# A change to a kernel

A Trainium2 kernel in Tile for eight cores. Each change is traced through the code before it is run; then its result is given, and at the end why.

## The inputs

From the reference program:

~~~python
kernel_name = 'mk_conv_attn_hybrid_d2_conv_nchw384_r2_3d1904'
~~~

The reference program's inputs, by name, type and shape, before any split over the cores:

~~~text
x: bfloat16 [16, 192, 32, 32]
L0_conv_ln_g: bfloat16 [192, 32, 32]
L0_conv_ln_b: bfloat16 [192, 32, 32]
L0_conv_wq_p: bfloat16 [8, 24, 24]
L0_conv_bq_p: bfloat16 [8, 24]
L0_conv_wq_d: bfloat16 [192, 1, 3, 3]
L0_conv_bq_d: bfloat16 [192]
L0_conv_wk_p: bfloat16 [8, 24, 24]
L0_conv_bk_p: bfloat16 [8, 24]
L0_conv_wk_d: bfloat16 [192, 1, 3, 3]
L0_conv_bk_d: bfloat16 [192]
L0_conv_wv_p: bfloat16 [8, 24, 24]
L0_conv_bv_p: bfloat16 [8, 24]
L0_conv_wv_d: bfloat16 [192, 1, 3, 3]
L0_conv_bv_d: bfloat16 [192]
L0_conv_alpha: bfloat16 [8]
L0_conv_w_f: bfloat16 [192, 192]
L0_conv_b_f: bfloat16 [192]
L1_attn_W_qkv: bfloat16 [576, 192]
L1_attn_W_proj: bfloat16 [192, 192]
L1_attn_b_proj: bfloat16 [192]
L1_ffn_gate_w: bfloat16 [192, 4]
L1_ffn_gate_b: bfloat16 [4]
L1_ffn_w1: bfloat16 [4, 192, 768]
L1_ffn_b1: bfloat16 [4, 768]
L1_ffn_w2: bfloat16 [4, 768, 192]
L1_ffn_b2: bfloat16 [4, 192]
~~~

## The kernel

This version passes the check below. Parts that the changes do not touch are left out, as marked.

~~~python
import numpy as np
import ml_dtypes
import concourse.bass as bass
import concourse.tile as tile
from concourse import mybir
from concourse.libnrt import PhysicalAddress
from concourse.kernels.custom_comms.operand import get_peer_info
F32 = mybir.dt.float32
BF = mybir.dt.bfloat16
ACT = mybir.ActivationFunctionType
OP = mybir.AluOpType
AX = mybir.AxisListType
NI = 2
THRESH = 6143.5
SC = 32 ** -0.5
ALL = ("core_a", "core_b", "hbm")
def input_shard_spec():
    return {"x": (ALL, None, None, None)}
def logical_to_pa(arm, rank):
    want = arm.logical - arm.logical % 8 + rank
    for pnc in range(8):
        pa = PhysicalAddress(arm.pa.node_id, arm.pa.rid, pnc)
        if pa.to_logical() == want:
            return pa
    raise AssertionError("rank not on this chip")
def kernel(tc, ins, outs):
    nc = tc.nc
    ins = {k: v[tuple(slice(None) for _ in v.shape)] for k, v in ins.items()}
    out = outs[0][:, :, :, :]
    V = nc.vector
    S = nc.scalar
    G = nc.gpsimd
    PE = nc.tensor
    pid = nc.sync.partition_id()
    scratch = nc.dram_tensor("gather_scratch", [16, 192, 1024], BF)
# ... lines 36 to 42 left out
    with st:
        const = st.enter_context(tc.sbuf_pool(name="const", bufs=1))
        work = st.enter_context(tc.sbuf_pool(name="work", bufs=2))
        small = st.enter_context(tc.sbuf_pool(name="small", bufs=2))
        st2 = ExitStack()
        persist = st.enter_context(tc.sbuf_pool(name="persist", bufs=1))
        xs1p = st.enter_context(tc.sbuf_pool(name="xs1p", bufs=1))
        setup = st2.enter_context(tc.sbuf_pool(name="setup", bufs=1))
        st.enter_context(tc.manual_schedule(engines={mybir.EngineType.PE, mybir.EngineType.Activation, mybir.EngineType.SP, mybir.EngineType.Pool}))
        ps = st.enter_context(tc.psum_pool(name="ps", bufs=4))
        ps2 = st.enter_context(tc.psum_pool(name="ps2", bufs=2))
        def pa(shape, dt=F32):
            t = ps.tile([128, 512], F32, tag="a", name="pa")
            return t
        xin = ins["x"]
        def cview(t):
            return t.rearrange("(k j p) a b -> k p j (a b)", j=4, k=2)
        eps = const.tile([128, 1], F32, name="eps")
        V.memset(eps[:], 1e-5)
        S.preload_act_table_set("natural_log_exp_and_others")
        xraw = [setup.tile([96, 2, 1024], BF, name=f"xraw{b}") for b in range(NI)]
        gsb = setup.tile([96, 2, 1024], BF, name="gsb")
        bsb = setup.tile([96, 2, 1024], BF, name="bsb")
        natw = setup.tile([96, 3, 2, 25], BF, name="natw")
        wdn = setup.tile([96, 3, 2, 9], BF, name="wdn")
        bdn = setup.tile([96, 3, 2], BF, name="bdn")
# ... lines 69 to 78 left out
        wqn = setup.tile([96, 6, 192], BF, name="wqn")
        nc.sync.dma_start(out=wqn[:], in_=ins["L1_attn_W_qkv"].rearrange("(h f) c -> f h c", f=96))
        wpn = setup.tile([96, 2, 192], BF, name="wpn")
        nc.sync.dma_start(out=wpn[:], in_=ins["L1_attn_W_proj"].rearrange("(j p) f -> p j f", p=96))
        wfn = setup.tile([96, 2, 8, 32], BF, name="wfn")
# ... lines 84 to 86 left out
        bpj = setup.tile([96, 2], BF, name="bpj")
        nc.sync.dma_start(out=bpj[:], in_=ins["L1_attn_b_proj"].rearrange("(j p) -> p j", p=96))
        bpr = setup.tile([97, 192], BF, name="bpr")
        nc.sync.dma_start(out=bpr[96:97, :], in_=ins["L1_attn_b_proj"].unsqueeze(0))
        alf = setup.tile([128, 8], BF, name="alf")
        nc.sync.dma_start(out=alf[:], in_=ins["L0_conv_alpha"].partition_broadcast(128))
        resw = const.tile([97, 2, 96], BF, name="resw")
# ... lines 94 to 96 left out
        ident = const.tile([128, 128], BF, name="ident")
        G.memset(ident[:], 1.0)
        G.affine_select(out=ident[:], in_=ident[:], pattern=[[-1, 128]], compare_op=OP.is_equal, fill=0.0, base=0, channel_multiplier=1)
        avg = const.tile([96, 96], F32, name="avg")
        V.memset(avg[:], 1.0 / 96.0)
        wqk = const.tile([128, 8, 3, 64], BF, name="wqk")
        wv = const.tile([128, 8, 3, 32], BF, name="wv")
        G.memset(wqk[:].bitcast(F32), 0.0)
        G.memset(wv[:].bitcast(F32), 0.0)
        wA = setup.tile([96, 3, 2, 9, 32], BF, name="wA")
# ... lines 107 to 109 left out
        for b in range(NI):
            xs.append((xs1p if b else setup).tile([128, 8, 34 * 32], BF, name=f"xs{b}"))
            xc.append(persist.tile([100, 2, 1024], BF, name=f"xc{b}"))
# ... lines 113 to 118 left out
        def image_ln_gen(b):
            st6 = small.tile([96, 4, 6], F32, name="st6")
            for k in range(4):
                V.bn_stats(out=st6[:, k, :], in_=xraw[b][:, k // 2, (k % 2) * 512:(k % 2) * 512 + 512])
            mv = small.tile([96, 2], F32, name="mv")
            V.bn_aggr(out=mv[:], in_=st6[:])
            me = small.tile([96, 2], F32, name="me")
            V.tensor_copy(me[:, 0:1], mv[:, 0:1])
            V.scalar_tensor_tensor(out=me[:, 1:2], in0=mv[:, 0:1], scalar=mv[:, 0:1], in1=mv[:, 1:2], op0=OP.mult, op1=OP.add)
            p = pa(None)
            PE.matmul(p[0:96, 0:2], lhsT=avg[:], rhs=me[:], start=True, stop=True)
            mg = small.tile([96, 2], F32, name="mg")
            V.tensor_copy(mg[:], p[0:96, 0:2])
            var = small.tile([96, 1], F32, name="var")
            V.scalar_tensor_tensor(out=var[:], in0=mg[:, 0:1], scalar=mg[:, 0:1], in1=mg[:, 1:2], op0=OP.mult, op1=OP.subtract)
            rs = small.tile([96, 1], F32, name="rs")
            S.activation(var[:], var[:], ACT.Ln, scale=-1.0, bias=eps[0:96])
            S.activation(rs[:], var[:], ACT.Exp, scale=-0.5)
            nm = small.tile([96, 1], F32, name="nm")
# ... lines 138 to 158 left out
        for w in (2, 0, 1):
# ... lines 160 to 162 left out
            p = ps.tile([128, 1024], BF, tag="a", name="p")
# ... lines 164 to 172 left out
        bmask = const.tile([128, 4, 32], F32, name="bmask")
# ... lines 174 to 177 left out
        ral = const.tile([128, 2], F32, name="ral")
        for j in range(4):
            V.reciprocal(ral[32 * j:32 * j + 32, :], alf[32 * j:32 * j + 32].rearrange("p (k j) -> p j k", j=4)[:, j])
        w1 = const.tile([97, 2, 4, 768], BF, name="w1")
# ... lines 182 to 184 left out
        w2 = const.tile([128, 4, 6, 192], BF, name="w2")
        nc.sync.dma_start(out=w2[:], in_=ins["L1_ffn_w2"].rearrange("e (k p) d -> p e k d", p=128))
        gw = const.tile([97, 2, 4], BF, name="gw")
        nc.sync.dma_start(out=gw[0:96], in_=ins["L1_ffn_gate_w"].rearrange("(j p) e -> p j e", p=96))
        nc.sync.dma_start(out=gw[96:97, 0], in_=ins["L1_ffn_gate_b"].unsqueeze(0))
        b2r = persist.tile([32, 192], BF, name="b2r")
        nc.sync.dma_start(out=b2r[:], in_=ins["L1_ffn_b2"].unsqueeze(0).to_broadcast([8, 4, 192]))
        b2b = const.tile([32, 8, 192], BF, name="b2b")
        G.affine_select(out=b2b[:], in_=b2r[:].unsqueeze(1).to_broadcast([32, 8, 192]), pattern=[[-4, 8], [0, 192]], compare_op=OP.is_ge, fill=0.0, base=0, channel_multiplier=1)
        G.affine_select(out=b2b[:], in_=b2b[:], pattern=[[4, 8], [0, 192]], compare_op=OP.is_ge, fill=0.0, base=3, channel_multiplier=-1)
        wfT = const.tile([128, 2, 192], BF, name="wfT")
        wT = const.tile([96, 2, 3, 6, 32], BF, name="wT")
        w2T = const.tile([97, 2, 192], BF, name="w2T")
        def weight_prep():
            for k in range(2):
                p = ps.tile([128, 1024], BF, tag="a", name="p")
# ... lines 201 to 204 left out
            for ch in range(2):
                p = ps.tile([128, 1024], BF, tag="a", name="p")
# ... lines 207 to 211 left out
            wpT = setup.tile([96, 2, 192], BF, name="wpT")
            p = ps.tile([128, 1024], BF, tag="a", name="p")
# ... lines 214 to 217 left out
            yield
            p = pa(None)
            for f in range(2):
                for m in range(2):
                    PE.matmul(p[0:96, f * 192:f * 192 + 192], lhsT=wpn[:, m, f * 96:f * 96 + 96], rhs=wpT[:, m, :], start=(m == 0), stop=(m == 1), skip_group_check=True)
            S.copy(w2T[0:96], p[0:96, 0:384].rearrange("p (m c) -> p m c", m=2))
            p = pa(None)
            for m in range(2):
                PE.matmul(p[96:97, 0:192], lhsT=bpj[:, m:m + 1], rhs=wpT[:, m, :], start=(m == 0), stop=(m == 1), skip_group_check=True)
            V.tensor_tensor(out=w2T[96:97, 0, :], in0=p[96:97, 0:192], in1=bpr[96:97, :], op=OP.add)
            yield
        RS = [const.tile([128, 8, 6], F32, name=f"rs{b}") for b in range(NI)]
        ones = const.tile([128, 1], F32, name="ones")
        V.memset(ones[:], 1.0)
        GE = [mybir.EngineType.PE, mybir.EngineType.Activation, mybir.EngineType.DVE, mybir.EngineType.Pool, mybir.EngineType.SP]
        osb = const.tile([96, NI, 2, 1024], BF, name="osb")
# ... lines 234 to 236 left out
        TT = [None, None]
        QKV = [None, None]
        AN = [None, None]
        UT = [work.tile([97, 2, 1024], BF, name=f"uT{b}", bufs=1) for b in range(NI)]
        AT = work.tile([97, 2, 1024], BF, name="aT", bufs=1)
        VA = [work.tile([128, 8, 6, 33], BF, name=f"va{b}", bufs=1) for b in range(NI)]
# ... lines 243 to 246 left out
        GATE = [None, None]
        def conv_gen(b):
            qk = work.tile([128, 8, 512], BF, name="qk", bufs=1)
            vs = work.tile([128, 2, 1024], BF, name="vs", bufs=2)
            conv[b] = (qk, vs)
            def v_part():
                for k in range(2):
                    for half in range(2):
                        p = pa(None)
                        for dy in range(3):
                            c = (16 * half + dy) * 32
                            for i in range(4):
                                PE.matmul(p[32 * i:32 * i + 32, :], lhsT=wv[:, 4 * k + i, dy, :], rhs=xs[b][:, 4 * k + i, c:c + 512],
                                          start=(dy == 0), stop=(dy == 2), skip_group_check=True)
                        (S.copy if half and not b else V.tensor_copy)(vs[:, k, half * 512:half * 512 + 512], p[:, :])
                        yield
            def qk_part():
                for tt in range(8):
                    p = pa(None)
                    for h in range(8):
                        ov = p[:, :].rearrange("p (w h d) -> p h w d", w=2, h=8)[:, h]
# ... lines 268 to 271 left out
                        if h == 3:
                            yield
                    (S.copy if tt % 2 and not b else V.tensor_copy)(qk[:, tt, :], p[:, :])
                    yield
            parts = (v_part, qk_part) if b == 0 else (qk_part, v_part)
            for part in parts:
                yield from part()
        def chan_attn_gen(b):
            qk, vs = conv[b]
            pl = pa(None)
            for k in range(2):
                for tt in range(8):
                    PE.matmul(pl[:, k * 128:k * 128 + 128], lhsT=qk[:, tt, 256 + k * 128:384 + k * 128], rhs=qk[:, tt, k * 128:k * 128 + 128],
                              start=(k == 0 and tt == 0), stop=(tt == 7), skip_group_check=True)
            lg = small.tile([128, 2, 128], F32, name="lg", bufs=1)
            for k in range(2):
                V.scalar_tensor_tensor(out=lg[:, k, :], in0=pl[:, k * 128:k * 128 + 128], scalar=ral[:, k:k + 1], in1=bmask[:].rearrange("p j d -> p (j d)"), op0=OP.mult, op1=OP.add)
            mx = small.tile([128, 2], F32, name="mx")
            V.tensor_reduce(out=mx[:], in_=lg[:], axis=AX.X, op=OP.max)
            V.tensor_scalar(out=mx[:], in0=mx[:], scalar1=-1.0, scalar2=None, op0=OP.mult)
            sm = small.tile([128, 2], F32, name="sm")
# ... lines 293 to 295 left out
            at = small.tile([128, 2, 128], BF, name="at", bufs=1)
            V.tensor_tensor(out=at[:], in0=lg[:], in1=sm[:].unsqueeze(2).to_broadcast([128, 2, 128]), op=OP.mult)
            yield
            p = ps.tile([128, 1024], BF, tag="a", name="p")
            for k in range(2):
                PE.transpose(p[:, k * 128:k * 128 + 128], at[:, k, :], ident[:])
            abd = small.tile([128, 2, 128], BF, name="abd", bufs=1)
            V.tensor_copy(abd[:], p[:, 0:256].rearrange("p (k c) -> p k c", k=2))
            yield
            pm = pa(None)
            for k in range(2):
                PE.matmul(pm[:, k * 192:k * 192 + 192], lhsT=abd[:, k, :], rhs=wfT[:, k, :], start=(k == 0), stop=True, skip_group_check=True)
            mt = small.tile([128, 2, 192], BF, name="mt")
            V.tensor_copy(mt[:], pm[:, 0:384].rearrange("p (k c) -> p k c", k=2))
            yield
            t1 = work.tile([128, 8, 192], F32, name="t1", bufs=2)
            t1s[b] = t1
            for tp in range(4):
                p = pa(None)
                for u in range(2):
                    c = (2 * tp + u) * 128
                    for k in range(2):
                        PE.matmul(p[:, u * 192 + k * 96:u * 192 + k * 96 + 96], lhsT=xc[b][0:97, k, c:c + 128], rhs=resw[:, k, :],
                                  start=(u == 0 and k == 0), stop=False, skip_group_check=True)
                    for k in range(2):
                        PE.matmul(p[:, u * 192:u * 192 + 192], lhsT=vs[:, k, c:c + 128], rhs=mt[:, k, :], start=False, stop=(k == 1), skip_group_check=True)
                (V.tensor_copy if b else S.copy)(t1[:, 2 * tp:2 * tp + 2, :], p[:, 0:384].rearrange("p (t c) -> p t c", t=2))
                yield
        def token_ln_gen(src, dst, split):
            tn = work.tile([128, 8, 192], BF, name="tn", bufs=1)
            for half in range(2):
                h0 = 4 * half
                s6 = small.tile([128, 4, 6], F32, name="s6")
                m2 = small.tile([128, 4, 2], F32, name="m2")
# ... lines 330 to 332 left out
                r8 = small.tile([128, 4], F32, name="r8")
                S.activation(r8[:], m2[:, :, 1], ACT.Ln, bias=eps[:])
                S.activation(r8[:], r8[:], ACT.Exp, scale=-0.5)
                n8 = small.tile([128, 4], F32, name="n8")
# ... lines 337 to 344 left out
        def to_channels(tn, dst, halves=(0, 1)):
            for half in halves:
                pp = ps.tile([128, 1024], BF, tag="a", name="p")
                for q in range(4):
                    for ch in range(2):
                        PE.transpose(pp[0:96, ch * 512 + q * 128:ch * 512 + q * 128 + 128], tn[:, half * 4 + q, ch * 96:ch * 96 + 96], ident[:])
                V.tensor_copy(dst[0:96, :, half * 512:half * 512 + 512], pp[0:96, :].rearrange("p (c t) -> p c t", c=2))
                yield
        def qkv_gen(b):
            tT = work.tile([97, 2, 1024], BF, name="tT", bufs=1)
            yield from token_ln_gen(t1s[b], tT, b == 0)
            qT = work.tile([128, 2, 1024], BF, name="qT", bufs=2)
            kT = work.tile([128, 2, 1024], BF, name="kT", bufs=2)
            va = VA[b]
            an = work.tile([128, 8, 192], BF, name=f"an{b}", bufs=1)
            AN[b] = an
            QKV[b] = (qT, kT, va)
            for g in range(2):
                for half in range(2):
                    for w, dst in ((0, kT), (1, qT)):
                        n = 128 if g == 0 else 64
                        p = pa(None)
                        for ch in range(2):
                            PE.matmul(p[0:n, :], lhsT=wT[:, ch, w, 4 * g:4 * g + n // 32, :], rhs=tT[0:96, ch, half * 512:half * 512 + 512], start=(ch == 0), stop=(ch == 1))
                        (S.copy if w and not b else V.tensor_copy)(dst[0:n, g, half * 512:half * 512 + 512], p[0:n, :])
                        yield
            for tp in range(4):
                p = pa(None)
                for u in range(2):
                    tt = 2 * tp + u
# ... lines 375 to 377 left out
                yield
        off = [sum(1024 - 128 * z for z in range(kt)) for kt in range(9)]
        PT = {}
        late = []
        def score_gen(b, pr):
            qT, kT, va = QKV[b]
            if not late:
                st2.close()
                late.append(st.enter_context(tc.sbuf_pool(name="late", bufs=1, reuse_waits="tile")))
            pT = late[0].tile([128, 2, off[8]], BF, name="pT", bufs=2)
            PT[b, pr] = pT
            for kt in range(8):
                L = 1024 - 128 * kt
                for q0 in range(0, L, 512):
                    n = min(512, L - q0)
                    p2 = ps2.tile([128, 2, 512], F32, tag="s", name="p2")
                    for u in range(2):
                        h = 2 * pr + u
                        g, i = h // 4, h % 4
                        PE.matmul(p2[:, u, 0:n], lhsT=kT[32 * i:32 * i + 32, g, kt * 128:kt * 128 + 128],
                                  rhs=qT[32 * i:32 * i + 32, g, kt * 128 + q0:kt * 128 + q0 + n], start=True, stop=True)
                    S.activation(pT[:, :, off[kt] + q0:off[kt] + q0 + n], p2[:, :, 0:n], ACT.Exp, scale=SC)
                    if q0 == 0:
                        dg = pT[:, :, off[kt]:off[kt] + 128]
                        G.affine_select(out=dg, in_=dg, pattern=[[0, 2], [1, 128]], compare_op=OP.is_ge, fill=0.0, base=0, channel_multiplier=-1)
                    yield
        def pv_gen(b, pr):
            qT, kT, va = QKV[b]
            pT = PT[b, pr]
            anv = AN[b][:].rearrange("p t (h d) -> p t h d", d=32)
            for qh in range(2):
                p = pa(None)
                pvw = p[:, 0:264].rearrange("p (t u d) -> p t u d", t=4, u=2)
                for q in range(4):
                    qt = 4 * qh + q
                    for u in range(2):
                        for kt in range(qt + 1):
                            o = off[kt] + (qt - kt) * 128
                            PE.matmul(pvw[:, q, u, :], lhsT=pT[:, u, o:o + 128], rhs=va[:, kt, 2 * pr + u, :],
                                      start=(q == 0 and u == 0 and kt == 0), stop=(kt == qt), skip_group_check=True)
                    if q < 3:
                        yield
                rsum = RS[b][:, 4 * qh:4 * qh + 4, 2 * pr:2 * pr + 2]
                V.reciprocal(rsum, pvw[:, :, :, 32])
                V.tensor_tensor(out=anv[:, 4 * qh:4 * qh + 4, 2 * pr:2 * pr + 2, :], in0=pvw[:, :, :, 0:32],
                                in1=rsum.unsqueeze(3).to_broadcast([128, 4, 2, 32]), op=OP.mult)
                yield
        def guard_gen(b):
            ok = small.tile([128, 8, 6], F32, name="ok", bufs=1)
            cnt = small.tile([128, 1], F32, name="cnt", bufs=1)
            V.tensor_scalar(out=ok[:], in0=RS[b][:], scalar1=1e-30, scalar2=None, op0=OP.is_ge)
            V.scalar_tensor_tensor(out=ok[:], in0=RS[b][:], scalar=1e30, in1=ok[:], op0=OP.is_le, op1=OP.mult)
            V.tensor_reduce(out=cnt[:], in_=ok[:].rearrange("p t h -> p (t h)"), axis=AX.X, op=OP.add)
            yield
            p = pa(None)
            PE.matmul(p[0:1, 0:1], lhsT=cnt[:], rhs=ones[:], start=True, stop=True)
            flag = small.tile([1, 1], mybir.dt.int32, name="flag", bufs=2)
            V.tensor_scalar(out=flag[:], in0=p[0:1, 0:1], scalar1=THRESH, scalar2=None, op0=OP.is_lt)
            yield
            fv = nc.values_load(flag[0:1, 0:1], engines=GE, min_val=0, max_val=1)
            with tc.If(fv > 0, preferred_fallthrough_block=False):
                exact_attention(b)
            yield
        def exact_attention(b):
            qT, kT, va = QKV[b]
            an = AN[b]
            pool = late[0].tile([128, off[8] * 2], BF, name="pT", bufs=2)
            wide = pool[:, 0:1920]
            row = pool[:, 1920:3968].bitcast(F32)
            prow = pool[:, 3968:4992]
            pcol = pool[:, 4992:6016]
            qb = pool[:, 6016:6272].rearrange("p (g c) -> p g c", g=2)
            G.memset(wide, 0.0)
            G.affine_select(out=wide, in_=wide, pattern=[[-1, 1920]], compare_op=OP.is_ge, fill=-3.0e38, base=896, channel_multiplier=1)
            rst = late[0].tile([128, 3], F32, name="rst", bufs=1)
            with tc.For_i(0, 8, 1) as qt:
                V.tensor_copy(qb[:, 0, :], qT[:, 0, bass.ds(qt * 128, 128)])
                V.tensor_copy(qb[0:64, 1, :], qT[0:64, 1, bass.ds(qt * 128, 128)])
                for h in range(6):
                    g, i = h // 4, h % 4
                    p2 = ps2.tile([128, 2, 512], F32, tag="s", name="p2")
                    for u in range(2):
                        PE.matmul(p2[:, u, :], lhsT=qb[32 * i:32 * i + 32, g, :], rhs=kT[32 * i:32 * i + 32, g, u * 512:u * 512 + 512], start=True, stop=True)
                    V.tensor_tensor(out=row, in0=p2[:].rearrange("p u n -> p (u n)"), in1=wide[:, bass.ds(896 - qt * 128, 1024)], op=OP.add)
                    V.tensor_reduce(out=rst[:, 0:1], in_=row, axis=AX.X, op=OP.max)
                    V.tensor_scalar(out=rst[:, 0:1], in0=rst[:, 0:1], scalar1=-SC, scalar2=None, op0=OP.mult)
                    S.activation(prow, row, ACT.Exp, scale=SC, bias=rst[:, 0:1], accum_out=rst[:, 1:2])
                    V.reciprocal(rst[:, 2:3], rst[:, 1:2])
                    pt = ps.tile([128, 1024], BF, tag="a", name="p")
                    for kt in range(8):
                        PE.transpose(pt[:, kt * 128:kt * 128 + 128], prow[:, kt * 128:kt * 128 + 128], ident[:])
                    V.tensor_copy(pcol, pt[:])
                    po = pa(None)
                    for kt in range(8):
                        PE.matmul(po[:, 0:32], lhsT=pcol[:, kt * 128:kt * 128 + 128], rhs=va[:, kt, h, 0:32], start=(kt == 0), stop=(kt == 7))
                    V.tensor_scalar(out=an[:, bass.ds(qt, 1), h * 32:h * 32 + 32].rearrange("p o d -> p (o d)"), in0=po[:, 0:32], scalar1=rst[:, 2:3], scalar2=None, op0=OP.mult)
        def proj_gen(b):
            t1 = t1s[b]
            aT = AT
            yield from to_channels(AN[b], aT)
            for tp in range(4):
                p = pa(None)
                for u in range(2):
                    tt = 2 * tp + u
                    for ch in range(2):
                        n = 97 if ch == 0 else 96
                        PE.matmul(p[:, u * 192:u * 192 + 192], lhsT=aT[0:n, ch, tt * 128:tt * 128 + 128], rhs=w2T[0:n, ch, :], start=(u == 0 and ch == 0), stop=(ch == 1), skip_group_check=True)
                V.tensor_tensor(out=t1[:, 2 * tp:2 * tp + 2, :], in0=p[:, 0:384].rearrange("p (t c) -> p t c", t=2), in1=t1[:, 2 * tp:2 * tp + 2, :], op=OP.add)
                yield
        def gate_gen(b):
            t2 = t1s[b]
            uT = UT[b]
            yield from token_ln_gen(t2, uT, False)
            pg = pa(None)
            for tt in range(8):
                for ch in range(2):
                    n = 97 if ch == 0 else 96
                    PE.matmul(pg[:, tt * 4:tt * 4 + 4], lhsT=uT[0:n, ch, tt * 128:tt * 128 + 128], rhs=gw[0:n, ch, :], start=(tt == 0 and ch == 0), stop=(ch == 1), skip_group_check=True)
            sc = small.tile([128, 8, 4], F32, name="sc")
            GATE[b] = sc
            gm = small.tile([128, 8], F32, name="gm")
            pgv = pg[:, 0:32].rearrange("p (t e) -> p t e", e=4)
            V.tensor_reduce(out=gm[:], in_=pgv, axis=AX.X, op=OP.max)
            V.tensor_tensor(out=sc[:], in0=pgv, in1=gm[:].unsqueeze(2).to_broadcast([128, 8, 4]), op=OP.subtract)
            S.activation(sc[:], sc[:], ACT.Exp)
            V.tensor_reduce(out=gm[:], in_=sc[:], axis=AX.X, op=OP.add)
            V.reciprocal(gm[:], gm[:])
            V.tensor_tensor(out=sc[:], in0=sc[:], in1=gm[:].unsqueeze(2).to_broadcast([128, 8, 4]), op=OP.mult)
            wn = small.tile([128, 8, 4], F32, name="wn")
            cm = small.tile([128, 8, 3], F32, name="cm")
            V.memset(wn[:], 0.0)
            for d in range(1, 4):
                m = 4 - d
                V.tensor_tensor(out=cm[:, :, 0:m], in0=sc[:, :, 0:m], in1=sc[:, :, d:4], op=OP.is_ge)
                V.tensor_tensor(out=wn[:, :, 0:m], in0=wn[:, :, 0:m], in1=cm[:, :, 0:m], op=OP.add)
                V.tensor_scalar(out=cm[:, :, 0:m], in0=cm[:, :, 0:m], scalar1=-1.0, scalar2=1.0, op0=OP.mult, op1=OP.add)
                V.tensor_tensor(out=wn[:, :, d:4], in0=wn[:, :, d:4], in1=cm[:, :, 0:m], op=OP.add)
            V.scalar_tensor_tensor(out=sc[:], in0=wn[:], scalar=1.5, in1=sc[:], op0=OP.is_gt, op1=OP.mult)
            V.tensor_reduce(out=gm[:], in_=sc[:], axis=AX.X, op=OP.add)
            V.tensor_scalar(out=gm[:], in0=gm[:], scalar1=1e-9, scalar2=None, op0=OP.add)
            V.reciprocal(gm[:], gm[:])
            V.tensor_tensor(out=sc[:], in0=sc[:], in1=gm[:].unsqueeze(2).to_broadcast([128, 8, 4]), op=OP.mult)
            scb = small.tile([128, 32], BF, name="scb")
            V.tensor_copy(scb[:], sc[:].rearrange("p t e -> p (t e)"))
            yield
        def bias_gen(b):
            t2 = t1s[b]
            scb = small.tile([128, 32], BF, name="scb")
            V.tensor_copy(scb[:], GATE[b][:].rearrange("p t e -> p (t e)"))
            pgt = ps.tile([128, 1024], BF, tag="a", name="p")
            PE.transpose(pgt[0:32, 0:128], scb[:], ident[:])
            gT = small.tile([32, 128], BF, name="gT")
            V.tensor_copy(gT[:], pgt[0:32, 0:128])
            yield
            for tp in range(4):
                p = pa(None)
                for u in range(2):
                    PE.matmul(p[:, u * 192:u * 192 + 192], lhsT=gT[:], rhs=b2b[:, 2 * tp + u, :], start=(u == 0), stop=True, skip_group_check=True)
                V.tensor_tensor(out=t2[:, 2 * tp:2 * tp + 2, :], in0=p[:, 0:384].rearrange("p (t c) -> p t c", t=2), in1=t2[:, 2 * tp:2 * tp + 2, :], op=OP.add)
                yield
        HT = {}
        YB = {}
        def w1_gen(b, half, e):
            hT = late[0].tile([128, 6, 512], BF, name="hT", bufs=3)
            HT[b, half, e] = hT
            uT = UT[b]
            for kp in range(3):
                p2 = ps2.tile([128, 2, 512], F32, tag="s", name="p2")
                for u in range(2):
                    k = 2 * kp + u
                    for ch in range(2):
                        n = 97 if ch == 0 else 96
                        PE.matmul(p2[:, u, :], lhsT=w1[0:n, ch, e, k * 128:k * 128 + 128], rhs=uT[0:n, ch, half * 512:half * 512 + 512], start=(ch == 0), stop=(ch == 1))
                S.activation(hT[:, 2 * kp:2 * kp + 2, :], p2[:], ACT.Gelu)
                yield
        def w2_gen(b, half, e):
# ... lines 554 to 556 left out
            if e == 0:
                YB[b, half] = late[0].tile([128, 4, 192], BF, name="yb", bufs=2)
            yb = YB[b, half]
            for qp in range(2):
                p = pa(None)
                for u in range(2):
                    q = 2 * qp + u
                    for k in range(6):
                        PE.matmul(p[:, u * 192:u * 192 + 192], lhsT=hT[:, k, q * 128:q * 128 + 128], rhs=w2[:, e, k, :], start=(u == 0 and k == 0), stop=(k == 5), skip_group_check=True)
                    if u == 0:
                        yield
# ... lines 568 to 573 left out
        def out_gen(b, half):
            yb = YB[b, half]
            pp = ps.tile([128, 1024], BF, tag="a", name="p")
            for q in range(4):
                for ch in range(2):
                    PE.transpose(pp[0:96, ch * 512 + q * 128:ch * 512 + q * 128 + 128], yb[:, q, ch * 96:ch * 96 + 96], ident[:])
            V.tensor_copy(osb[:, b, :, half * 512:half * 512 + 512], pp[0:96, :].rearrange("p (c t) -> p c t", c=2))
            gather(b, half * 512, 512)
            yield
        def gather(b, c0, n):
            for ch in range(2):
                nc.sync.dma_start(out=out[b, ch * 96:ch * 96 + 96].rearrange("c i j -> c (i j)")[:, c0:c0 + n], in_=osb[:, b, ch, c0:c0 + n])
            with tc.collective(replica_groups=[list(range(8))], shared_outs=[scratch[:]], sems=1, alternate_barrier_sems=True) as cc:
                for arm in tc.SwitchCoreId([mybir.EngineType.Pool]):
                    r = arm.logical % 8
                    if r != 0:
                        pa0 = logical_to_pa(arm, 0)
                        info = get_peer_info(arm.pa, pa0)
                        for ch in range(2):
                            cc.remote_dma(scratch[2 * r + b, ch * 96:ch * 96 + 96, c0:c0 + n], osb[:, b, ch, c0:c0 + n], remote_sem=cc.sems[0],
                                          pid=info.peer_pid, routing_id=info.peer_routing_id, dma_engine_mask=info.peer_dma_mask)
                    else:
# ... lines 596 to 598 left out
                        for rr in range(1, 8):
                            pr_ = logical_to_pa(arm, rr)
                            inc += 2 * bin(get_peer_info(pr_, arm.pa).peer_dma_mask).count("1")
                        cc.wait_inc(cc.sems[0], inc, acquire=[view])
                        ov = out[2:16].rearrange("(r b) c i j -> b r c (i j)", b=2)[b, :, :, c0:c0 + n]
                        nc.gpsimd.dma_start(out=ov, in_=view)
        clock = {"P": 16.0, "A": 18.0, "V": 19.0, "G": 22.0, "D": 16.0}
        table = ["E"]
        slots = {"a": [16.0] * 4, "s": [16.0] * 2}
        done = {}
        HOP = 0.06
        class Stream:
            def __init__(self, name, gen, specs, prio):
                self.name, self.gen, self.specs, self.prio = name, gen, specs, prio
                self.i = 0
                self.held = None
            def start(self):
                spec = self.specs[self.i]
                t = clock["P"] if spec.get("pe", 0) else 0.0
                for k in spec.get("needs", ()):
                    if k not in done:
                        return None
                    t = max(t, done[k])
                if spec.get("chain", True) and self.i and spec.get("after", True):
                    t = max(t, done[self.name, self.i - 1])
                if spec.get("acq"):
                    t = max(t, min(slots[spec["acq"]]))
                return t
            def emit(self):
                spec = self.specs[self.i]
                t = self.start()
                if spec.get("acq"):
                    pool = slots[spec["acq"]]
                    self.held = (pool, pool.index(min(pool)))
                    pool[self.held[1]] = 1e9
                if spec.get("pe", 0):
                    t += spec["pe"]
                    clock["P"] = t
                for eng, dur, *tab in spec.get("post", ()):
                    u = max(t + HOP, clock[eng])
                    if tab and tab[0] != table[0]:
                        table[0] = tab[0]
                        u += 1.3
                    t = u + dur
                    clock[eng] = t
                if spec.get("rel"):
                    pool, k = self.held
                    pool[k] = t
                done[self.name, self.i] = t
                self.i += 1
                if spec.get("key"):
                    done[spec["key"]] = t
                if next(self.gen, "end") == "end":
                    assert self.i >= len(self.specs), self.name
                if self.i == len(self.specs):
                    done[self.name] = t
                    assert next(self.gen, "end") == "end", self.name
        def plan(streams):
            while True:
                best = None
                for sm in streams:
                    if sm.i == len(sm.specs):
                        continue
                    t = sm.start()
                    if t is None:
                        continue
                    k = (max(t - clock["P"], 0.12), sm.prio)
                    if best is None or k < best[0]:
                        best = (k, sm)
                if best is None:
                    break
                LOG.append((best[1].name, best[1].i, best[1].start(), clock["P"]))
                best[1].emit()
                LOG[-1] += (clock["P"], done[best[1].name, best[1].i - 1])
            assert all(sm.i == len(sm.specs) for sm in streams), [(sm.name, sm.i) for sm in streams if sm.i < len(sm.specs)]
        def lazy(f, *a):
            yield from f(*a)
        streams = []
        LOG = []
        def add(name, gen, specs, prio):
            streams.append(Stream(name, gen, specs, prio))
        done["x0"] = 26.6
        add("ln1", image_ln_gen(1), [
            dict(pe=0.1, post=[("V", 2.6), ("A", 0.5, "E")], needs=["x0"]),
            dict(post=[("V", 1.7), ("D", 2.4), ("G", 1.0)]),
            dict(post=[("V", 1.7), ("D", 2.4), ("G", 1.0)], key="x1")], 0)
        add("wp", weight_prep(), [
            dict(pe=0.3, post=[("A", 0.5)], acq="a", rel=1), dict(pe=0.5, post=[("A", 1.1)], acq="a", rel=1),
            dict(pe=0.2, post=[("A", 0.4)], acq="a", rel=1), dict(pe=0.5, post=[("A", 0.6)], acq="a", rel=1)], 4)
        def att(b):
            o = 1 - b
            vq = [dict(pe=0.85, post=[("A" if not b and i % 2 else "V", 0.6)], acq="a", rel=1, after=False, needs=[f"x{b}"]) for i in range(4)]
            qq = []
            for i in range(8):
                qq.append(dict(pe=0.45, acq="a", after=False, needs=[f"x{b}"] + (["ca0a"] if b else [])))
                qq.append(dict(pe=0.45, rel=1, after=False, post=[("A" if not b and i % 2 else "V", 0.6)]))
            cv = vq + qq if b == 0 else qq + vq
            cv[-1]["key"] = f"conv{b}"
            add(f"cv{b}", conv_gen(b), cv, 0 if b == 0 else 5)
            add(f"ca{b}", lazy(chan_attn_gen, b), [
                dict(pe=1.0, post=[("V", 1.0), ("A", 0.8, "E"), ("V", 0.5)], acq="a", rel=1, key=f"ca{b}a", needs=[f"conv{b}"] + (["ca0"] if b else [])),
                dict(pe=0.15, post=[("V", 0.25)], acq="a", rel=1),
                dict(pe=0.3, post=[("V", 0.5)], acq="a", rel=1, needs=["wp"])]
                + [dict(pe=0.5, post=[("V" if b else "A", 0.5)], acq="a", rel=1, after=(i == 0), key=f"t1{b}{i}") for i in range(4)], 1 if b == 0 else 5)
            ln = []
            for h in range(2):
                ln.append(dict(post=[("V", 1.5), ("A", 0.4, "E"), ("V", 0.8 if b == 0 else 1.3)], after=False, needs=[f"t1{b}{2 * h + 1}"] + (["qkv0", "ga0"] if b else [])))
                ln.append(dict(pe=0.6, post=[("V", 0.6)], acq="a", rel=1, key=f"tT{b}{h}"))
            kq = []
            for g in range(2):
                for h in range(2):
                    for w in range(2):
                        kq.append(dict(pe=0.55, post=[("A" if w and not b else "V", 0.6)], acq="a", rel=1, after=False, key=f"kq{b}{g}{h}{w}", needs=[f"tT{b}{h}"]))
            vv = [dict(pe=0.45, post=[("V", 0.5)], acq="a", rel=1, after=False, key=f"va{b}{i}") for i in range(4)]
            add(f"qkv{b}", lazy(qkv_gen, b), ln + kq + vv, 1 if b == 0 else 5)
            prev2 = {(0, 0): [], (0, 1): [], (0, 2): ["pv00"], (1, 0): ["pv01"], (1, 1): ["pv02"], (1, 2): ["pv10"]}
            for pr in range(3):
                st_ = []
                kt_last = {}
                for kt in range(8):
                    L = 1024 - 128 * kt
                    for q0 in range(0, L, 512):
                        n = min(512, L - q0)
                        nd = [f"kq{b}{pr // 2}{h}{w}" for h in range(2) for w in range(2)] + ["wp", "cv0", "ca0"]
                        if kt == 0 and q0 == 0:
                            nd = nd + prev2[b, pr] + ([f"sc{b}{pr - 1}"] if pr else (["sc02"] if b else []))
                        kt_last[kt] = len(st_)
                        st_.append(dict(pe=0.1 + n / 1700.0, post=[("A", 0.19 + 2 * n / 1430.0, "E")], acq="s", rel=1, after=False, needs=nd))
                add(f"sc{b}{pr}", lazy(score_gen, b, pr), st_, 2)
                pv_ = []
                for qh in range(2):
                    for q in range(4):
                        kt = 4 * qh + q
                        d = dict(pe=0.03 * 2 * (kt + 1), after=False, needs=[(f"sc{b}{pr}", kt_last[kt]), f"va{b}{kt // 2}"] + ([f"pv{b}{pr - 1}"] if pr and kt == 0 else []))
                        if q == 0:
                            d["acq"] = "a"
                        if q == 3:
                            d["rel"] = 1
                            d["post"] = [("V", 0.6)]
                        pv_.append(d)
                add(f"pv{b}{pr}", lazy(pv_gen, b, pr), pv_, 4 if (b, pr) == (0, 0) else 6)
            add(f"gd{b}", lazy(guard_gen, b), [
                dict(post=[("V", 0.4)], needs=[f"pv{b}2"]), dict(pe=0.1, post=[("V", 0.2)], acq="a", rel=1), dict(pe=0.4, post=[("V", 0.1)], extra=1.5)], 3)
            pj = [dict(pe=0.45, post=[("V", 0.6)], acq="a", rel=1, needs=[f"gd{b}"], key=f"aT{b}0"), dict(pe=0.45, post=[("V", 0.6)], acq="a", rel=1, after=False, key=f"aT{b}1")]
            pj += [dict(pe=0.45, post=[("V", 0.5)], acq="a", rel=1, after=False, needs=[f"aT{b}{i // 2}"], key=f"t2{b}{i}") for i in range(4)]
            add(f"pj{b}", lazy(proj_gen, b), pj, 3)
            ga = []
            for h in range(2):
                ga.append(dict(post=[("V", 1.5), ("A", 0.4, "E"), ("V", 1.3)], after=False, needs=[f"t2{b}{2 * h + 1}"] + (["qkv1"] if b else [])))
                ga.append(dict(pe=0.6, post=[("V", 0.6)], acq="a", rel=1, key=f"uT{b}{h}"))
            ga.append(dict(pe=0.3, post=[("V", 0.3), ("A", 0.3, "E"), ("V", 2.5)], acq="a", rel=1))
            add(f"ga{b}", lazy(gate_gen, b), ga, 3)
            add(f"bi{b}", lazy(bias_gen, b), [dict(pe=0.1, post=[("V", 0.2)], acq="a", rel=1, needs=[f"ga{b}"])]
                + [dict(pe=0.2, post=[("V", 0.5)], acq="a", rel=1, after=(i == 0)) for i in range(4)], 7)
        att(0)
        att(1)
        units = [(b, h, e) for b in range(NI) for h in range(2) for e in range(4)]
        for n_, (b, h, e) in enumerate(units):
            nm = f"{b}{h}{e}"
            p1 = f"w1{units[n_ - 1][0]}{units[n_ - 1][1]}{units[n_ - 1][2]}" if n_ else None
            p2_ = f"w2{units[n_ - 1][0]}{units[n_ - 1][1]}{units[n_ - 1][2]}" if n_ else None
            w1n = [f"uT{b}{h}"] + ([p1] if p1 else ["sc12"]) + (["w2%d%d%d" % units[n_ - 3]] if n_ >= 3 else [])
            add(f"w1{nm}", lazy(w1_gen, b, h, e), [dict(pe=1.07, post=[("A", 0.92, "L")], acq="s", rel=1, after=False, needs=w1n) for _ in range(3)], 8)
            w2n = [f"w1{nm}", f"ga{b}", f"bi{b}"] + ([p2_] if p2_ else [])
            w2s = []
            for qp in range(2):
                w2s.append(dict(pe=0.6, acq="a", after=False, needs=w2n))
                w2s.append(dict(pe=0.6, rel=1, after=False, post=[("V", 0.6)]))
            add(f"w2{nm}", lazy(w2_gen, b, h, e), w2s, 9)
            if e == 3:
                add(f"ou{b}{h}", lazy(out_gen, b, h), [dict(pe=0.5, post=[("V", 0.6)], acq="a", rel=1, needs=[f"w2{nm}"])], 7)
        plan(streams)
        print("PLAN", clock)
        for x in LOG:
            print("LOG %s.%d start %.2f pe0 %.2f pe1 %.2f done %.2f" % x)
~~~

## The check

Each version is built for the chip and then run in the instruction-level simulator with its race detector on. The run must end, and the outputs must be finite and agree with the reference within bounds. A version can fail by a data race, a semaphore race, a deadlock, NaN or inf, wrong values, a read of memory that it has not written, or a refusal by the build. The simulator fills memory that was never written with NaN and refuses most reads of bytes that still belong to an earlier tile. Tile gives a tile its slot at its first write; tiles of one tag take their slots in the order in which the code first writes them, while other ready work may be reordered; a deadlock over slots is found when the kernel is built.

## Change 1, to the kernel above

~~~diff
--- before.py
+++ after.py
@@ -441,15 +441,16 @@
         def exact_attention(b):
             qT, kT, va = QKV[b]
             an = AN[b]
-            pool = late[0].tile([128, off[8] * 2], BF, name="pT", bufs=2)
-            wide = pool[:, 0:1920]
-            row = pool[:, 1920:3968].bitcast(F32)
-            prow = pool[:, 3968:4992]
-            pcol = pool[:, 4992:6016]
-            qb = pool[:, 6016:6272].rearrange("p (g c) -> p g c", g=2)
+            ga = work.tile([128, 8, 512], BF, name="qk", bufs=1)[:].rearrange("p t c -> p (t c)")
+            gb = work.tile([128, 2, 1024], BF, name="vs", bufs=2)
+            wide = ga[:, 0:1920]
+            row = ga[:, 1920:3968].bitcast(F32)
+            prow = gb[:, 0]
+            pcol = gb[:, 1]
+            qb = small.tile([128, 2, 128], BF, name="qb", bufs=1)
             G.memset(wide, 0.0)
             G.affine_select(out=wide, in_=wide, pattern=[[-1, 1920]], compare_op=OP.is_ge, fill=-3.0e38, base=896, channel_multiplier=1)
-            rst = late[0].tile([128, 3], F32, name="rst", bufs=1)
+            rst = small.tile([128, 3], F32, name="rst", bufs=1)
             with tc.For_i(0, 8, 1) as qt:
                 V.tensor_copy(qb[:, 0, :], qT[:, 0, bass.ds(qt * 128, 128)])
                 V.tensor_copy(qb[0:64, 1, :], qT[0:64, 1, bass.ds(qt * 128, 128)])
@@ -652,6 +653,7 @@
                     assert self.i >= len(self.specs), self.name
                 if self.i == len(self.specs):
                     done[self.name] = t
+                    done[self.name + "!"] = clock["P"]
                     assert next(self.gen, "end") == "end", self.name
         def plan(streams):
             while True:
@@ -702,7 +704,7 @@
                 + [dict(pe=0.5, post=[("V" if b else "A", 0.5)], acq="a", rel=1, after=(i == 0), key=f"t1{b}{i}") for i in range(4)], 1 if b == 0 else 5)
             ln = []
             for h in range(2):
-                ln.append(dict(post=[("V", 1.5), ("A", 0.4, "E"), ("V", 0.8 if b == 0 else 1.3)], after=False, needs=[f"t1{b}{2 * h + 1}"] + (["qkv0", "ga0"] if b else [])))
+                ln.append(dict(post=[("V", 1.5), ("A", 0.4, "E"), ("V", 0.8 if b == 0 else 1.3)], after=False, needs=[f"t1{b}{2 * h + 1}"] + ([("qkv0", 3)] if b else [])))
                 ln.append(dict(pe=0.6, post=[("V", 0.6)], acq="a", rel=1, key=f"tT{b}{h}"))
             kq = []
             for g in range(2):
@@ -711,7 +713,7 @@
                         kq.append(dict(pe=0.55, post=[("A" if w and not b else "V", 0.6)], acq="a", rel=1, after=False, key=f"kq{b}{g}{h}{w}", needs=[f"tT{b}{h}"]))
             vv = [dict(pe=0.45, post=[("V", 0.5)], acq="a", rel=1, after=False, key=f"va{b}{i}") for i in range(4)]
             add(f"qkv{b}", lazy(qkv_gen, b), ln + kq + vv, 1 if b == 0 else 5)
-            prev2 = {(0, 0): [], (0, 1): [], (0, 2): ["pv00"], (1, 0): ["pv01"], (1, 1): ["pv02"], (1, 2): ["pv10"]}
+            prev2 = {(0, 0): [], (0, 1): [], (0, 2): ["pv00!"], (1, 0): ["pv01!"], (1, 1): ["pv02!"], (1, 2): ["pv10!"]}
             for pr in range(3):
                 st_ = []
                 kt_last = {}
@@ -738,13 +740,13 @@
                         pv_.append(d)
                 add(f"pv{b}{pr}", lazy(pv_gen, b, pr), pv_, 4 if (b, pr) == (0, 0) else 6)
             add(f"gd{b}", lazy(guard_gen, b), [
-                dict(post=[("V", 0.4)], needs=[f"pv{b}2"]), dict(pe=0.1, post=[("V", 0.2)], acq="a", rel=1), dict(pe=0.4, post=[("V", 0.1)], extra=1.5)], 3)
+                dict(post=[("V", 0.4)], needs=[f"pv{b}2", "ca1"]), dict(pe=0.1, post=[("V", 0.2)], acq="a", rel=1), dict(pe=0.4, post=[("V", 0.1)], extra=1.5)], 3)
             pj = [dict(pe=0.45, post=[("V", 0.6)], acq="a", rel=1, needs=[f"gd{b}"], key=f"aT{b}0"), dict(pe=0.45, post=[("V", 0.6)], acq="a", rel=1, after=False, key=f"aT{b}1")]
             pj += [dict(pe=0.45, post=[("V", 0.5)], acq="a", rel=1, after=False, needs=[f"aT{b}{i // 2}"], key=f"t2{b}{i}") for i in range(4)]
             add(f"pj{b}", lazy(proj_gen, b), pj, 3)
             ga = []
             for h in range(2):
-                ga.append(dict(post=[("V", 1.5), ("A", 0.4, "E"), ("V", 1.3)], after=False, needs=[f"t2{b}{2 * h + 1}"] + (["qkv1"] if b else [])))
+                ga.append(dict(post=[("V", 1.5), ("A", 0.4, "E"), ("V", 1.3)], after=False, needs=[f"t2{b}{2 * h + 1}", ("qkv1", 3)] + ([("ga0", 3)] if b else [])))
                 ga.append(dict(pe=0.6, post=[("V", 0.6)], acq="a", rel=1, key=f"uT{b}{h}"))
             ga.append(dict(pe=0.3, post=[("V", 0.3), ("A", 0.3, "E"), ("V", 2.5)], acq="a", rel=1))
             add(f"ga{b}", lazy(gate_gen, b), ga, 3)
@@ -757,7 +759,7 @@
             nm = f"{b}{h}{e}"
             p1 = f"w1{units[n_ - 1][0]}{units[n_ - 1][1]}{units[n_ - 1][2]}" if n_ else None
             p2_ = f"w2{units[n_ - 1][0]}{units[n_ - 1][1]}{units[n_ - 1][2]}" if n_ else None
-            w1n = [f"uT{b}{h}"] + ([p1] if p1 else ["sc12"]) + (["w2%d%d%d" % units[n_ - 3]] if n_ >= 3 else [])
+            w1n = [f"uT{b}{h}"] + ([p1] if p1 else ["sc12"]) + (["w2%d%d%d!" % units[n_ - 3]] if n_ >= 3 else [])
             add(f"w1{nm}", lazy(w1_gen, b, h, e), [dict(pe=1.07, post=[("A", 0.92, "L")], acq="s", rel=1, after=False, needs=w1n) for _ in range(3)], 8)
             w2n = [f"w1{nm}", f"ga{b}", f"bi{b}"] + ([p2_] if p2_ else [])
             w2s = []
~~~

### Trace

1. The hunks in order.
- Hunk 1 (`exact_attention`): the `pT` buffer from `late` is replaced by a `qk` tile (`work`, bufs=1), a `vs` tile (`work`, bufs=2) and a new `qb` tile (`small`, bufs=1). `rst` moves from `late` to `small`.
- Hunk 2 (`emit`): a finished stream also records `done[self.name + "!"] = clock["P"]`.
- Hunk 3: the layer-norm steps of `qkv1` need `("qkv0", 3)` in place of `"qkv0"` and `"ga0"`. Tags `tn`, `tT` and the small statistics are concerned.
- Hunk 4: `prev2` uses the "!" keys (tag `pT`, bufs=2).
- Hunk 5: `gd{b}` also needs `ca1`.
- Hunk 6: `ga{b}` needs `("qkv1", 3)`, and `ga1` also `("ga0", 3)`.
- Hunk 7: `w1` needs the "!" key of the `w2` stream three units back (tag `hT`, bufs=3).

2. Shapes in hunk 1. `[128, 8, 512]` flattens to 4096 columns. `wide` is 0:1920 and `row` is 1920:3968, which is 2048 bf16 or 1024 F32, starting at byte 3840, a multiple of 4. The mask slice is `bass.ds(896 - qt * 128, 1024)`: qt=0 gives 896:1920, qt=3 gives 512:1536, qt=7 gives 0:1024, all inside `wide`. `gb[:, 0]` and `gb[:, 1]` are 1024 columns each; `prow` and `pcol` are sliced up to 7*128+128 = 1024. Shapes agree.

3. Who writes before the first read? `G.memset(wide, 0.0)` and the select fill `wide`; `row` is written by the add before the max, `prow` by `S.activation`, `pcol` by the copy of `pt`. `rst` columns 0, 1 and 2 are each written before use. In `qb`, plane 0 is written on 128 partitions and plane 1 on 0:64. For h=4 and 5, g=1 and i=0, 1, so the matmul reads partitions 0:64 of plane 1 only. Nothing unwritten is read. GpSimd touches only SBUF here, as before.

4. Can the `qk` slot still be needed when `ga` takes it? The one slot passes from conv 0 to conv 1, whose `qq` steps need `ca0a`, and then to the guard. The readers of conv 1's `qk` are the `pl` matmuls in `chan_attn_gen(1)`. `gd0` and `gd1` both carry `"ca1"` in their first step, and `done["ca1"]` is set only when all seven steps of that stream have been emitted. The `ga` write is thus coded after every reader of `qk`. The line `needs=[f"pv{b}2", "ca1"]` closes it.

5. The `vs` slots: `vs` of image 0 and of image 1 occupy both. `gb` for b=0 follows vs0, last read by the t1 matmuls of `ca0`; `ca1` itself needs `ca0`. `gb` for b=1 comes after `gd1`'s needs, when vs1 has also been read. No accessor is coded after its successor's first write.

6. Does `gd0` on `ca1` close a cycle in the planner? `ca1` needs `conv1`, `ca0` and `wp`; `conv1` needs `x1` and `ca0a`. None leads back to `gd0`. `pj0` follows `gd0`, and `ga0` needs `t20*` and `("qkv1", 3)`. `qkv1` needs `t11*` from `ca1` and `("qkv0", 3)`. The graph runs one way, so `plan` ends with every stream emitted.

7. The tuple keys: `emit` writes `done[self.name, self.i] = t`, so `("qkv0", 3)` is the same key form, and `score` steps already enter `needs` as tuples. Step 3 is the second half's transpose step, since `ln` appends two entries per half. The inner yields of `token_ln_gen` are partly left out; the printed specs tie `tT{b}1` to index 3.

8. `tn` has one slot and four users. The needs now give qkv0 through step 3, then `qkv1` 0 to 3, then `ga0` 0 to 3 (which needs `("qkv1", 3)`), then `ga1` (which needs `("ga0", 3)`). Each user's last transpose of `tn` is emitted before the next user's first write. This chain replaces the dropped `"ga0"` of hunk 3 without a gap.

9. `tT` also has one slot, and its readers in image 0 run past step 3: eight `kq` and four `vv` steps. Could `qkv1` step 1 write `tT` before those are emitted? Its first step needs `t111`, hence all twenty conv 1 steps and at least the first five steps of `ca1`. All are prio 5 against prio 1 for `qkv0`, and all twelve pending steps carry `after=False`. They become ready when `tT00` and `tT01` are done, and win a tie at 0.12. Conv 1 is about 10 units of PE time. By the planner's numbers `qkv0` is fully emitted first.

10. Even with a late reader, Tile would order the slot change after that reader; a wrong overwrite would not follow, only a possible stall. Step 9 makes that unlikely. `qT` and `kT` have two slots, and `VA`, `AN`, `UT` are separate per image, so an earlier `qkv1` meets none of them.

11. `AT` is one tile shared by both images, so an interleaved `pj1` would spoil values. `pj1` waits on `gd1`, hence `pv12`, `sc12`, `pv10`; `sc11` needs `pv02!`. `gd0` needs only `pv02` and `ca1`, and kq of image 1 itself needs `ca1`. `pj0` has prio 3 and precedes in the list, with all of `sc12` and `pv12` still to go when it is ready. The planner keeps them apart.

12. The "!" keys are set in the same `if` as `done[self.name]`, so the emission order that they enforce is the same and only the estimated time is earlier. `pT` for (0,2) still follows all of `pv00`, and (1,0) follows `pv01!`; `hT` of unit 3 still follows `w2` of unit 0. Earlier estimates can make PE wait, not read early. `exact_attention` no longer occupies a `pT` slot, and no other line relied on that allocation.

13. PSUM inside the guard: `pt` and `po` take `a` slots and `p2` takes `s` slots. A half-done `pv` stream can hold one `a` slot; `cv1` can hold none because `ca1` has ended. `w2` cannot be running, since it needs `ga0` and `bi0` behind `gd0`, and for b=1 at most one such stream is open. Free slots remain.

14. Space: `small` gains 512 bytes for `qb` and a padded 12 bytes for `rst`, the latter removed from `late`; `qk` and `vs` keep their sizes. The total is not formed here, and the growth is small.

15. Weighing: the riskiest new access is the `wide` memset into the single `qk` slot, closed by `"ca1"` in the `gd` needs; next is `tT` in step 9, which rests on the planner's priorities and timings. No certain fault was found. The forecast is that the version passes, with remaining doubt on the `tT` order and on SBUF space.

Verdict before the run: it passes the check (chance of passing: 82 in 100).

### Result

The version deadlocked.

~~~text
concourse.bass_interp.DeadlockException: Deadlock detected!
Tile p_1891 (needed by I-1860, BassTileConditionalBlock from kernel.py::438) is waiting for a slot of tag 'a' of pool 'ps' (bufs=4); only 1 of that tag's slots is held (by pa_1813), but this control-flow block can't start until as many are free as its body uses.
If the tiles on a line above must be live at the same time, raise bufs= for their tag or give some of them another tag.
Core 0, ins I-2051, InstMatmult from kernel.py::416 deadlocked waiting for instruction I-1860, BassTileConditionalBlock from kernel.py::438 to start in instruction I-2051
Core 0, ins I-2052, InstMatmult from kernel.py::416 deadlocked waiting for instruction I-2051, InstMatmult from kernel.py::416 to start in instruction I-2052
Core 0, ins I-2053, InstMatmult from kernel.py::416 deadlocked waiting for instruction I-2052, InstMatmult from kernel.py::416 to start in instruction I-2053
Core 0, ins I-2059, InstMatmult from kernel.py::416 deadlocked waiting for instruction I-2057, InstMatmult from /op
~~~

## Trying a fix

The `If` of `guard_gen` (I-1860) cannot start: its body cycles `pt` and `po` through all four `a` slots, and `pa_1813` holds one. I-2051 to I-2053, matmuls at line 416 (the message's place for what are likely `pv_gen`'s), stand behind the `If` in PE's fixed order, so the slot never comes free. `pv_gen` takes its tile at q=0 and releases it at q=3, with yields between. Hunk 3 set it off: without "ga0", `qkv1`, `sc10` and `pv10` no longer wait for `gd0`, while hunk 5 holds `gd0` back for `ca1`. Step 13 allowed one held slot; the block needs all four. A repair can emit the `If` only with no `a` tile half done. Done in `start`, this also covers open `w2` streams at `gd1`, and hunk 3's overlap stays.

~~~diff
--- before.py
+++ after.py
@@ -616,4 +616,6 @@
             def start(self):
                 spec = self.specs[self.i]
+                if spec.get("idle") and max(slots[spec["idle"]]) >= 1e9:
+                    return None
                 t = clock["P"] if spec.get("pe", 0) else 0.0
                 for k in spec.get("needs", ()):
@@ -741,5 +743,5 @@
                 add(f"pv{b}{pr}", lazy(pv_gen, b, pr), pv_, 4 if (b, pr) == (0, 0) else 6)
             add(f"gd{b}", lazy(guard_gen, b), [
-                dict(post=[("V", 0.4)], needs=[f"pv{b}2", "ca1"]), dict(pe=0.1, post=[("V", 0.2)], acq="a", rel=1), dict(pe=0.4, post=[("V", 0.1)], extra=1.5)], 3)
+                dict(post=[("V", 0.4)], needs=[f"pv{b}2", "ca1"]), dict(pe=0.1, post=[("V", 0.2)], acq="a", rel=1), dict(pe=0.4, post=[("V", 0.1)], extra=1.5, idle="a")], 3)
             pj = [dict(pe=0.45, post=[("V", 0.6)], acq="a", rel=1, needs=[f"gd{b}"], key=f"aT{b}0"), dict(pe=0.45, post=[("V", 0.6)], acq="a", rel=1, after=False, key=f"aT{b}1")]
             pj += [dict(pe=0.45, post=[("V", 0.5)], acq="a", rel=1, after=False, needs=[f"aT{b}{i // 2}"], key=f"t2{b}{i}") for i in range(4)]
~~~

A slot is marked 1e9 from `acq` to `rel`, so the `If` is now emitted only when every `a` tile coded earlier has its last matmul and its copy coded. An open `pv` or `w2` stream needs nothing from the guard, so it can close and `plan` cannot stall. The guard's prio 3 beats their 6 and 9 afterwards. No memory is added. The shifted order could still expose a slot or shared-tile fault, such as on `AT`, which the first deadlock hid. Chance of passing: 83 in 100.

The patched version passed the check.

The run confirms that the block starts once no `a` tile is half done; the patched version was not run on a chip. The patch cures the fault. It gives up coding the guard's block inside an open `pv` or `w2` stream. By the code, making `pv10` need `gd0` would mend the printed case too, but that was not run and would not cover a `w2` stream open at `gd1`. The guard's prio 3 decides only among steps with the same estimated wait, where every wait up to 0.12 counts as 0.12; it does not always beat 6 and 9. That a `w2` tile has its reader coded by its `rel` step rests on lines 568 to 573, which are left out. "likely" is too weak: counted back from hunk 1's line 441, line 416 is `pv_gen`'s matmul. No run tested hunks 2 to 7 alone.

## Why change 1 failed

A conditional block is scheduled as one unit, and the message states the rule: it waits until as many slots are free as its body uses. `for h in range(6)` writes out 12 tiles of tag `a`, so the demand is the whole tag. Before the change `"ga0"` in the needs of `qkv1` kept every image-1 score and `pv` step behind `pj0` and `gd0`.

On a chip. The build stops while the instructions are being ordered, so no program exists and nothing reaches a chip.

The trace in hindsight. Step 13 went wrong. It noticed that "A half-done `pv` stream can hold one `a` slot" and closed with "Free slots remain", without comparing the free slots with what the block uses. The planner did not cover this either: the block's spec, `dict(pe=0.4, post=[("V", 0.1)], extra=1.5)`, has no `acq`.

Step 8 checked the dropped `"ga0"` only for `tn` ("without a gap"). It missed that the key also kept `pv10` behind `gd0`, which the needs of `kq`, `sc10` and `pv10` show.

Step 10 treats a stall over `tT` as mild, though in a fixed PE order such a stall can itself be a deadlock. Step 9 claims a planner order without running the planner. The patched version keeps the needs behind both steps and passed, so neither led to a fault in it. Step 6 holds for the planner's needs, but it says nothing about slots.

To carry over. When a change lets a stream that holds a slot across yields stay open over an `If` block, count every tile that the block's unrolled body takes of that tag, up to the tag's `bufs`, and compare it with the slots left free while that stream's next instructions are coded behind the block.
